# A change to a kernel

A Trainium2 kernel in raw Bass. Each change is traced through the code before it is run; then its result is given, and at the end why.

## The inputs

From the reference program:

~~~python
kernel_name = 'mk_gnn_resnorm_d4_gnn_r32_a03d55'
~~~

The reference program's inputs, by name, type and shape:

~~~text
x: float32 [3125, 64]
src: int32 [103125]
dst: int32 [103125]
edge_attr_64: float32 [103125, 64]
edge_weight: float32 [103125]
L0_gnn_W: float32 [64, 64]
L0_gnn_b: float32 [64]
L0_gnn_eps: float32 []
L1_gnn_qk_w: float32 [64, 64]
L1_gnn_qk_b: float32 [64]
L1_gnn_v_w: float32 [64, 64]
L1_gnn_v_b: float32 [64]
L1_gnn_o_w: float32 [64, 64]
L1_gnn_o_b: float32 [64]
L1_gnn_ln_g: float32 [64]
L1_gnn_ln_b: float32 [64]
L3_gnn_W_self: float32 [64, 64]
L3_gnn_b_self: float32 [64]
L3_gnn_W_self_high: float32 [64, 64]
L3_gnn_b_self_high: float32 [64]
L3_gnn_W_neigh: float32 [64, 64]
L3_gnn_b_neigh: float32 [64]
L3_gnn_W_neigh_high: float32 [64, 64]
L3_gnn_b_neigh_high: float32 [64]
L3_gnn_W_id: float32 [64, 64]
L3_gnn_b_id: float32 [64]
L3_gnn_w_att_low: float32 [1, 64]
L3_gnn_w_att_high: float32 [1, 64]
L3_gnn_w_att_mlp: float32 [1, 64]
L3_gnn_W_att: float32 [3, 3]
~~~

## The kernel

This version passes the check below. Parts that the changes do not touch are left out, as marked.

~~~python
from contextlib import ExitStack
import concourse.bass as bass
from concourse import mybir
P = 128
D = 64
NODES = 3125
EDGES = 103125
CHUNKS = -(-NODES // P)
NPAD = CHUNKS * P
LAST_NODES = NODES - (CHUNKS - 1) * P
FULL_TILES = EDGES // P
TILES = -(-EDGES // P)
TAIL_EDGES = EDGES - FULL_TILES * P
G = 8
GROUPS = -(-TILES // G)
LAST_TILES = TILES - (GROUPS - 1) * G
U = 4
ROUNDS = (GROUPS - 1) // U
# ... lines 19 to 24 left out
assert GROUPS == ROUNDS * U + 1 and TCOLS >= (GROUPS + 1) * G
GB = 9
WD = 42
# ... lines 28 to 43 left out
assert NG == BROUNDS * UB + 2 and NG % WB == 0 and NWB % WBUF == 0 and 3 * WD <= P
# ... lines 45 to 66 left out
def gnn_program(nc, ins, out):
    with ExitStack() as ctx:
        def sb(name, shape, dt=F32):
            return ctx.enter_context(nc.sbuf_tensor(name, shape, dt))
        def sem(name):
            return ctx.enter_context(nc.semaphore(name))
        qkv_table = nc.dram_tensor("qkv_table", [NPAD, 2 * D], F32, kind="Internal").ap()
        h0_table = nc.dram_tensor("h0_table", [NPAD, D], F32, kind="Internal").ap()
        h1_table = nc.dram_tensor("h1_table", [NPAD, D], F32, kind="Internal").ap()
        neigh_table = nc.dram_tensor("neigh_table", [NPAD, 2 * D], F32, kind="Internal").ap()
        weights_d = nc.dram_tensor("weight_matrix", [NG, P, CHUNKS * WD], F32, kind="Internal").ap()
# ... lines 78 to 114 left out
        idx = [sb(f"idx{k}", [P, max(G, GB)], I32) for k in range(U)]
        rows_g = ring(U, G, 2 * D + 1)
        attr = ring(U, G, D)
        msg = ring(U, G, D + 2)
        onehot = ring(U, G, P)
# ... lines 120 to 123 left out
        src_d, dst_d, w_d = ins["src"], ins["dst"], ins["edge_weight"]
# ... lines 125 to 136 left out
        def chained(dve, name):
            done, count = sem(f"{name}_chain"), [0]
            def link(instruction):
                count[0] += 1
                instruction.then_inc(done, 1)
                dve.wait_ge(done, count[0])
# ... lines 143 to 154 left out
        ld_edges, ld_w, ld_x, ld_base = sem("ld_edges"), sem("ld_w"), sem("ld_x"), sem("ld_base")
        cleared, consts, made = sem("cleared"), sem("consts"), sem("made")
        numbers_in, edges_t, edges_in, w_done, base0 = (sem("numbers_in"), sem("edges_t"), sem("edges_in"),
                                                        sem("w_done"), sem("base0"))
        counted = sem("counted")
        with ExitStack() as setup:
# ... lines 161 to 169 left out
            checks = setup_sb("checks", [1, 8])
# ... lines 171 to 175 left out
            with nc.Block() as block:
                @block.sync
                def _(sp):
# ... lines 179 to 185 left out
                    for n, (w, b) in enumerate(LINEAR):
                        sp.dma_start(w_stage[:, n, :], ins[w]).then_inc(ld_w, 16)
                        if b:
                            sp.dma_start(w_t[D:D + 1, n, :], ins[b].rearrange("(a d) -> a d", a=1)).then_inc(ld_w, 16)
                    full, last = node_rows(ins["x"])
# ... lines 191 to 195 left out
                def _(act):
# ... lines 197 to 208 left out
                    for n, name in enumerate(ROWS):
                        act.dma_start(rows[:, n, :], ins[name].partition_broadcast(P)).then_inc(ld_w, 16)
                    act.dma_start(w_att[:, :], ins["L3_gnn_W_att"].partition_broadcast(P)).then_inc(ld_w, 16)
                    act.dma_start(eps0[:, :], ins["L0_gnn_eps"].partition_broadcast(P)).then_inc(ld_w, 16)
# ... lines 213 to 232 left out
                def _(dve):
# ... lines 234 to 256 left out
                    dve.tensor_copy(src_idx[:, :], ps[:, PS_EDGE[0]:PS_EDGE[0] + TCOLS])
                    dve.tensor_scalar(src_c[:, :], ps[:, PS_EDGE[0]:PS_EDGE[0] + TCOLS], float(CENTRE), None,
                                      ALU.subtract).then_inc(edges_in, 1)
                    dve.wait_ge(edges_t, 2)
                    dve.tensor_copy(dst_g[:, :], ps[:, PS_EDGE[1]:PS_EDGE[1] + NG * GB]).then_inc(edges_in, 1)
                    dve.wait_ge(edges_t, 3)
                    link(dve.tensor_copy(weight[:, :], ps[:, PS_EDGE[2]:PS_EDGE[2] + TCOLS]))
                    link(dve.tensor_copy(w16[:, :], weight[:, :]))
                    link(dve.tensor_copy(w_hi[:, :], w16[:, :]))
                    link(dve.tensor_tensor(w_mid[:, :], weight[:, :], w_hi[:, :], ALU.subtract))
                    link(dve.tensor_scalar(w_mid[:, :], w_mid[:, :], MID, None, ALU.mult))
                    link(dve.tensor_reduce(wmax[:, 0:1], weight[:, :], AX_X, ALU.max))
                    link(dve.tensor_reduce(wmax[:, 1:2], weight[:, :], AX_X, ALU.min))
                    link(dve.tensor_scalar(wmax[:, 1:2], wmax[:, 1:2], -1.0, None, ALU.mult))
                    dve.tensor_tensor(wmax[:, 0:1], wmax[:, 0:1], wmax[:, 1:2], ALU.max).then_inc(edges_in, 1)
                    dve.wait_ge(ld_base, 5 * 16)
                    numbers, groups = firsts[0:1, 0:TILES], firsts[0:1, TILES:TILES + NG + 1]
                    link(dve.tensor_copy(numbers, first_dst[0:1, 0:TILES]))
                    dve.tensor_copy(groups, group_dst[0:1, 0:NG + 1]).then_inc(numbers_in, 1)
                    steps = stage_i[0:1, 0, :, :].rearrange("p b e -> p (b e)").bitcast(F32)
                    link(dve.tensor_tensor(steps[0:1, 0:TILES - 1], numbers[0:1, 1:TILES], numbers[0:1, 0:TILES - 1],
                                           ALU.subtract))
                    link(dve.tensor_reduce(checks[0:1, 0:1], steps[0:1, 0:TILES - 1], AX_X, ALU.min))
                    link(dve.tensor_scalar(checks[0:1, 4:5], checks[0:1, 0:1], 1.0, None, ALU.is_lt))
# ... lines 281 to 287 stand in the diff
                    link(dve.tensor_reduce(checks[0:1, 3:4], checks[0:1, 4:7], AX_X, ALU.max))
                    link(dve.tensor_copy(flag[:, :], checks[0:1, 3:4]))
                    group_cols = ps[:, PS_GROUP:PS_GROUP + NG].unsqueeze(2).broadcast_to([P, NG, GB])
                    by_group = dst_g[:, :].rearrange("p (g j) -> p g j", j=GB)
                    link(dve.tensor_tensor(by_group, by_group, group_cols, ALU.subtract))
                    link(dve.tensor_copy(dst_rel[:, :], ps[:, PS_EDGE[3]:PS_EDGE[3] + TCOLS]))
                    dve.wait_ge(w_done, 1)
                    dve.wait_ge(made, 3)
                    dve.tensor_copy(w_t[0:D, :, :], ps[0:D, PS_W:PS_W + 8 * D].rearrange("p (n d) -> p n d", d=D))
                    dve.tensor_copy(o_t[0:D, 0:D], ps[0:D, PS_W + BANK:PS_W + BANK + D])
                    link(dve.tensor_scalar(eps0_p1[:, :], eps0[:, :], 1.0, None, ALU.add))
                @block.tensor
                def _(pe):
                    def turn(n):
                        for b in range(TBLK):
                            t = pe.transpose(ps[:, PS_EDGE[n] + b * P:PS_EDGE[n] + (b + 1) * P],
                                             stage_f[:, n, b, :], ident[:, :])
                        t.then_inc(edges_t, 1)
                    pe.wait_ge(made, 1)
                    pe.wait_ge(numbers_in, 2)
                    turn(0)
                    turn(1)
                    turn(2)
                    pe.wait_ge(ld_w, LD_W)
# ... lines 312 to 325 left out
        def transpose_nodes(name):
            t_done, t_copied = sem(f"{name}_t_done"), sem(f"{name}_t_copied")
            banks = -(-CHUNKS // PER_BANK)
            with nc.Block() as block:
                @block.tensor
                def _(pe):
                    for c in range(CHUNKS):
                        t = pe.transpose(ps[0:D, c * P:(c + 1) * P], x[:, c, :], ident[:, :])
                        if c % PER_BANK == PER_BANK - 1 or c == CHUNKS - 1:
                            t.then_inc(t_done, 1)
                @block.scalar
                def _(act):
                    for b in range(banks):
                        end = min((b + 1) * BANK, NPAD)
                        act.wait_ge(t_done, b + 1)
                        nc.scalar.copy(x_t[0:D, b * BANK:end], ps[0:D, b * BANK:end]).then_inc(t_copied, 1)
                    act.wait_ge(t_copied, banks)
        pass_sems = {}
        def pass_sem(name):
            if name not in pass_sems:
                pass_sems[name] = sem(name)
            return pass_sems[name]
        def clear_pass_sems():
            with nc.Block() as block:
                @block.sync
                def _(sp):
                    with when(sp, GENERAL):
                        for s in pass_sems.values():
                            sp.sem_clear(s)
        def edge_pass(name, source, width, with_attr=False, weighted=False):
            gathered = [pass_sem(f"general_gathered{k}") for k in range(U)]
            attr_in = [pass_sem(f"general_attr_in{k}") for k in range(U)]
            tail_in = pass_sem("general_tail_in")
            staged, mm_done, onehot_in, hot, agg_free, added = (
                pass_sem("general_staged"), pass_sem("general_mm_done"), pass_sem("general_onehot_in"), pass_sem("general_hot"),
                pass_sem("general_agg_free"), pass_sem("general_added"))
            summed, msg_in, relu_in = pass_sem("general_summed"), pass_sem("general_msg_in"), pass_sem("general_relu_in")
            out_rows = D + 2 if with_attr else width
            lhs = msg if with_attr else rows_g
            def window_sums(b):
                return ps[0:out_rows, (b % 2) * G * P:(b % 2 + 1) * G * P]
            with nc.Block() as block:
                @block.gpsimd
                def _(pool):
                    with when(pool, GENERAL):
                        def stage(g, k):
                            pool.tensor_copy(idx[k][:, 0:G], src_idx[:, bass.ds(g * G, G)]).then_inc(staged, 1)
                        def gather(g, k):
                            for j in range(G):
                                pool.indirect_dma_start(rows_g[:, k, j, 0:width], None, source,
                                                        bass.IndirectOffsetOnAxis(ap=idx[k][:, j:j + 1], axis=0)
                                                        ).then_inc(gathered[k], 16)
                        stage(0, 0)
                        with pool.Fori(0, ROUNDS) as r:
                            for k in range(U):
                                g = r * U + k
                                pool.wait_ge(mm_done, g + 1)
                                pool.wait_ge(staged, g + 1)
                                stage(g + 1, (k + 1) % U)
# ... lines 385 to 388 left out
                if with_attr:
                    @block.sync
                    def _(sp):
                        with when(sp, GENERAL):
                            by_tile = ins["edge_attr_64"][0:FULL_TILES * P, :].rearrange("(t p) d -> p t d", p=P)
                            with sp.Fori(0, ROUNDS) as r:
                                for k in range(U):
                                    g = r * U + k
# ... lines 397 to 400 left out
                            sp.dma_start(attr[0:TAIL_EDGES, 0, LAST_TILES - 1, :],
                                         ins["edge_attr_64"][FULL_TILES * P:EDGES, :]).then_inc(tail_in, 16)
                            sp.wait_ge(tail_in, 16)
                            sp.dma_start(attr[:, 0, 0:LAST_TILES - 1, :], by_tile[:, (GROUPS - 1) * G:FULL_TILES, :]
                                         ).then_inc(attr_in[0], 16)
                    @block.scalar
                    def _(act):
                        with when(act, GENERAL):
                            act.sem_inc(msg_in, U)
                            def relu_group(g, k):
                                act.wait_ge(summed, g + 1)
                                act.wait_ge(mm_done, g + 1)
                                nc.scalar.activation(msg[:, k, :, 0:D], attr[:, k, :, :], ACT.Relu).then_inc(relu_in, 1)
                                act.wait_ge(relu_in, g + 1)
                                nc.scalar.copy(msg[:, k, :, D + 1:D + 2],
                                               weight[:, bass.ds(g * G, G)].unsqueeze(2)).then_inc(msg_in, 1)
                            with act.Fori(0, ROUNDS) as r:
                                for k in range(U):
                                    relu_group(r * U + k, k)
                            relu_group(GROUPS - 1, 0)
                @block.tensor
                def _(pe):
                    with when(pe, GENERAL):
                        pe.sem_inc(mm_done, 3)
                        def products(g, k, r, tiles):
                            if with_attr:
                                pe.wait_ge(msg_in, g + 1 + U)
                            else:
                                pe.wait_ge(gathered[k], (r + 1) * 16 * G)
                            pe.wait_ge(onehot_in, g + 1)
                            pe.wait_ge(agg_free, g + 1)
                            for j in range(tiles):
                                mm = pe.matmul(window_sums(k)[:, j * P:(j + 1) * P], lhsT=lhs[:, k, j, 0:out_rows],
                                               rhs=onehot[:, k, j, :], start=True, stop=True)
                            mm.then_inc(mm_done, 1)
                        with pe.Fori(0, ROUNDS) as r:
                            for k in range(U):
                                products(r * U + k, k, r, G)
                        products(GROUPS - 1, 0, ROUNDS, LAST_TILES)
                @block.vector
                def _(dve):
                    with when(dve, GENERAL):
                        dve.sem_inc(agg_free, 2)
                        def prepare(g, k, r):
                            if with_attr:
                                dve.wait_ge(gathered[k], (r + 1) * 16 * G)
                                dve.wait_ge(attr_in[k], (r + 1) * 16)
                                dve.tensor_tensor(attr[:, k, :, :], attr[:, k, :, :], rows_g[:, k, :, 0:D],
                                                  ALU.add).then_inc(summed, 1)
                            dve.wait_ge(mm_done, g + 1)
                            hot_k = onehot[:, k, :, :]
                            eq = dve.tensor_tensor(hot_k, iota[:, :].unsqueeze(1).broadcast_to([P, G, P]),
                                                   dst_rel[:, bass.ds(g * G, G)].unsqueeze(2).broadcast_to([P, G, P]),
                                                   ALU.is_equal)
                            if weighted:
                                eq.then_inc(hot, 1)
                                dve.wait_ge(hot, g + 1)
                                dve.tensor_tensor(hot_k, hot_k,
                                                  weight[:, bass.ds(g * G, G)].unsqueeze(2).broadcast_to([P, G, P]),
                                                  ALU.mult).then_inc(onehot_in, 1)
                            else:
                                eq.then_inc(onehot_in, 1)
                        def accumulate(g, k, tiles):
                            _, bases = nc.values_load_multi_w_load_instructions(
                                first_dst[0:1, bass.ds(g * G, tiles)], engines=DVE_ONLY, min_val=0,
                                max_val=NODES - 1, skip_runtime_bounds_check_because=IN_RANGE)
                            dve.wait_ge(mm_done, g + 4)
                            for j in range(tiles):
                                window = agg[0:out_rows, bass.ds(bases[j], P)]
                                add = dve.tensor_tensor(window, window, window_sums(k)[:, j * P:(j + 1) * P], ALU.add)
                                if j < tiles - 1:
                                    add.then_inc(added, 1)
                                    dve.wait_ge(added, g * (G - 1) + (j + 1))
                            add.then_inc(agg_free, 1)
                            dve.wait_ge(agg_free, g + 3)
                        prepare(0, 0, 0)
                        with dve.Fori(0, ROUNDS) as r:
                            for k in range(U):
                                g = r * U + k
                                k1 = (k + 1) % U
                                prepare(g + 1, k1, r + (k + 1) // U)
                                accumulate(g, k, G)
                        accumulate(GROUPS - 1, 0, LAST_TILES)
        def attention_pass(name, source):
            gathered = [pass_sem(f"general_gathered{k}") for k in range(U)]
            staged, mm_done, hot, agg_free, added = (
                pass_sem("general_staged"), pass_sem("general_mm_done"), pass_sem("general_hot"),
                pass_sem("general_agg_free"), pass_sem("general_added"))
            t_done, src_t_in, s_done, clipped, exped, probs_in = (
                pass_sem("general_t_done"), pass_sem("general_src_t_in"), pass_sem("general_s_done"), pass_sem("general_clipped"),
                pass_sem("general_exped"), pass_sem("general_probs_in"))
            ps_t = ps[:, 0:G * P]
            ps_s = ps[:, G * P:2 * G * P]
            ps_o = ps[0:D + 1, 2 * G * P:3 * G * P]
            with nc.Block() as block:
                @block.gpsimd
                def _(pool):
                    with when(pool, GENERAL):
                        def stage(g, k):
                            pool.tensor_copy(idx[k][:, 0:G], src_idx[:, bass.ds(g * G, G)]).then_inc(staged, 1)
                        def gather(g, k):
                            for j in range(G):
                                pool.indirect_dma_start(rows_g[:, k, j, 0:2 * D], None, source,
                                                        bass.IndirectOffsetOnAxis(ap=idx[k][:, j:j + 1], axis=0)
                                                        ).then_inc(gathered[k], 16)
                        stage(0, 0)
                        with pool.Fori(0, ROUNDS) as r:
                            for k in range(U):
                                g = r * U + k
                                pool.wait_ge(mm_done, g + 1)
                                pool.wait_ge(staged, g + 1)
                                stage(g + 1, (k + 1) % U)
                                gather(g, k)
                        pool.wait_ge(mm_done, GROUPS)
                        pool.wait_ge(staged, GROUPS)
                        gather(GROUPS - 1, 0)
                @block.tensor
                def _(pe):
                    with when(pe, GENERAL):
                        pe.sem_inc(mm_done, 3)
                        def turn(g, k, r):
                            pe.wait_ge(gathered[k], (r + 1) * 16 * G)
                            pe.wait_ge(src_t_in, g + 1)
                            for j in range(G):
                                t = pe.transpose(ps_t[:, j * P:(j + 1) * P], rows_g[:, k, j, 0:P], ident[:, :])
                            t.then_inc(t_done, 1)
                        def score(g):
                            _, bases = nc.values_load_multi_w_load_instructions(
                                first_dst[0:1, bass.ds(g * G, G)], engines=PE_ONLY, min_val=0,
                                max_val=NODES - 1, skip_runtime_bounds_check_because=IN_RANGE)
                            pe.wait_ge(src_t_in, g + 2)
                            pe.wait_ge(clipped, g + 1)
                            for j in range(G):
                                mm = pe.matmul(ps_s[:, j * P:(j + 1) * P], lhsT=src_t[:, j, :],
                                               rhs=qk_t[0:D, bass.ds(bases[j], P)], start=True, stop=True)
                            mm.then_inc(s_done, 1)
                        def products(g, k, tiles):
                            pe.wait_ge(probs_in, g + 1)
                            pe.wait_ge(agg_free, g + 1)
                            for j in range(tiles):
                                mm = pe.matmul(ps_o[:, j * P:(j + 1) * P], lhsT=rows_g[:, k, j, D:2 * D + 1],
                                               rhs=probs[:, j, :], start=True, stop=True)
                            mm.then_inc(mm_done, 1)
                        turn(0, 0, 0)
                        score(0)
                        with pe.Fori(0, ROUNDS) as r:
                            for k in range(U):
                                g = r * U + k
                                turn(g + 1, (k + 1) % U, r + (k + 1) // U)
# ... lines 550 to 567 left out
                def _(dve):
                    with when(dve, GENERAL):
# ... lines 570 to 599 left out
                        with dve.Fori(0, ROUNDS) as r:
                            for k in range(U):
                                g = r * U + k
                                dve.wait_ge(probs_in, g + 1)
                                clip(g + 1, (k + 1) % U)
                                accumulate(g, G)
                                pick(g + 1, (k + 1) % U)
                        accumulate(GROUPS - 1, LAST_TILES)
        def ring_memsets():
            ones_in = sem("ones_in")
# ... lines 610 to 616 left out
        def build_pass():
            onehot_src = build_sb("onehot_src", [P, 2 * BT, NPAD], F16)
            hot_dst = build_sb("hot_dst", [P, 2, GB, WD])
            cols = build_sb("cols", [P, 2, GB, 3, WD], F16)
# ... lines 621 to 623 left out
            w_out = build_sb("w_out", [P, 2, CHUNKS, WD])
            gathered = [sem(f"b_gathered{k}") for k in range(2)]
            attr_in = [sem(f"b_attr_in{k}") for k in range(2)]
            stored = [sem(f"b_stored{k}") for k in range(2)]
            staged, summed, msg_in, tail_in, relu_in, ones_b = (
                sem("b_staged"), sem("b_summed"), sem("b_msg_in"), sem("b_tail_in"), sem("b_relu_in"), sem("b_ones"))
            hot_in, cols_in, source_in, block_done, half_done = (
                sem("b_hot_in"), sem("b_cols_in"), sem("b_source_in"), sem("b_block_done"), sem("b_half_done"))
            hi_in, moved, w_free, agg_mm, agg_in = (
                sem("b_hi_in"), sem("b_moved"), sem("b_w_free"), sem("b_agg_mm"), sem("b_agg_in"))
            HALVES = ((0, HALF), (HALF, CHUNKS))
            area = ps[:, 0:CHUNKS * P].rearrange("p (c n) -> p c n", n=P)
            ps_agg = ps[0:D + 2, 7 * BANK:7 * BANK + WD]
            def parity_count(r, k):
                return r * (UB // 2) + k // 2 + 1
            with nc.Block() as block:
                @block.gpsimd
                def _(pool):
                    with when(pool, USUAL):
# ... lines 643 to 645 left out
                        def gather(g, k, tiles=GB):
# ... lines 647 to 649 left out
                            for j in range(tiles):
                                pool.indirect_dma_start(rows_b[:, k % 2, j, :], None, ins["x"],
                                                        bass.IndirectOffsetOnAxis(ap=idx[k % UB][:, j:j + 1], axis=0)
                                                        ).then_inc(gathered[k % 2], 16)
                        def add(r, k, rows_now, tiles=GB):
                            pool.wait_ge(gathered[k % 2], rows_now)
# ... lines 656 to 668 left out
                def _(sp):
                    with when(sp, USUAL):
                        by_tile = ins["edge_attr_64"][0:FULL_TILES * P, :].rearrange("(t p) d -> p t d", p=P)
# ... lines 672 to 689 left out
                        sp.dma_start(attr_b[0:TAIL_EDGES, 1, LAST_GB - 1, :],
                                     ins["edge_attr_64"][FULL_TILES * P:EDGES, :]).then_inc(tail_in, 16)
# ... lines 692 to 697 left out
                def _(act):
                    with when(act, USUAL):
# ... lines 700 to 716 left out
                        def take_hi(g, k, half_at, blocks_at):
                            act.wait_ge(w_free, g + 1)
                            act.wait_ge(half_done, half_at)
                            for h, (c0, c1) in enumerate(HALVES):
                                if h:
                                    act.wait_ge(block_done, blocks_at)
                                nc.scalar.copy(w_out[:, k % 2, c0:c1, :], area[:, c0:c1, WD:2 * WD]).then_inc(hi_in, 1)
# ... lines 724 to 736 left out
                def _(pe):
                    with when(pe, USUAL):
                        pe.sem_inc(block_done, 6)
                        pe.sem_inc(agg_mm, 2)
                        def products(g, k, b, tiles, last):
# ... lines 742 to 744 left out
                            for h, (c0, c1) in enumerate(HALVES):
                                if b == 0:
                                    pe.wait_ge(moved, 2 * g + 1 + h)
                                for j in range(tiles):
                                    rhs = cols[:, k % 2, b * BT + j, :, :]
                                    for c in range(c0, c1):
                                        mm = pe.matmul(area[:, c, 0:3 * WD],
# ... lines 752 to 777 left out
                def _(dve):
                    with when(dve, USUAL):
# ... lines 780 to 783 left out
                        def destinations(g, k):
                            dve.tensor_tensor(hot_dst[:, k % 2, :, :], iota[:, 0:WD].unsqueeze(1).broadcast_to([P, GB, WD]),
                                              dst_g[:, bass.ds(g * GB, GB)].unsqueeze(2).broadcast_to([P, GB, WD]),
# ... lines 787 to 794 left out
                        def move(g, k, base):
                            for h, (c0, c1) in enumerate(HALVES):
                                dve.wait_ge(hi_in, 2 * g + 1 + h)
                                dve.wait_ge(moved, 2 * g + 2 + h)
                                window = adj[:, c0:c1, bass.ds(base, WD)]
                                dve.tensor_tensor(window, window, area[:, c0:c1, 0:WD], ALU.add)
                                dve.scalar_tensor_tensor(w_out[:, k % 2, c0:c1, :], area[:, c0:c1, 2 * WD:3 * WD],
                                                         1.0 / MID, w_out[:, k % 2, c0:c1, :], ALU.mult, ALU.add
                                                         ).then_inc(moved, 1)
                        def add_sums(g, base):
                            dve.wait_ge(agg_mm, g + 3)
                            window = agg[0:D + 2, bass.ds(base, WD)]
# ... lines 807 to 833 left out
        def dense_attention():
            SR = 5
            LAG = 3
            s_done, clipped, exped, probs_in, sum_mm, sum_in = (
                sem("d1_s_done"), sem("d1_clipped"), sem("d1_exped"), sem("d1_probs_in"), sem("d1_sum_mm"),
                sem("d1_sum_in"))
# ... lines 840 to 909 left out
        def dense_weighted(name, nodes):
            loaded = [sem(f"{name}_loaded{k}") for k in range(WBUF)]
            mm_done, added, free = sem(f"{name}_mm_done"), sem(f"{name}_added"), sem(f"{name}_free")
            with ExitStack() as scope:
                wm = scope.enter_context(nc.sbuf_tensor(f"{name}_wm", [P, WBUF, WB, CHUNKS, WD], F32))
                ps_w = [ps[0:D, n * BANK:n * BANK + WB * WD] for n in range(WBUF)]
                with nc.Block() as block:
# ... lines 917 to 927 left out
                    def _(pe):
                        with when(pe, USUAL):
                            pe.sem_inc(mm_done, WBUF)
                            with pe.Fori(0, NWB // WBUF) as r:
                                for k in range(WBUF):
# ... lines 933 to 935 left out
                                    for c in range(CHUNKS):
                                        mm = pe.matmul(ps_w[k].rearrange("p (g n) -> p g n", n=WD),
# ... lines 938 to 941 left out
                    def _(dve):
                        with when(dve, USUAL):
                            dve.sem_inc(free, WBUF)
                            dve.sem_inc(added, 1)
                            with dve.Fori(0, NWB // WBUF) as r:
                                for k in range(WBUF):
# ... lines 948 to 952 left out
                                    for j in range(WB):
                                        dve.wait_ge(added, n * WB + j + 1)
                                        window = agg[0:D, bass.ds(bases[j], WD)]
                                        dve.tensor_tensor(window, window, ps_w[k][:, j * WD:(j + 1) * WD], ALU.add
# ... lines 957 to 959 left out
        def dense_neighbours():
            CR = 5
            EVEN, ODD = (CHUNKS + 1) // 2, CHUNKS // 2
            counts_a, counts_v, mm_done, out_in = sem("d4_counts_a"), sem("d4_counts_v"), sem("d4_mm"), sem("d4_out")
# ... lines 964 to 998 left out
                                for c in range(CHUNKS):
                                    if c % 2 == 0:
                                        pe.wait_ge(counts_a, b * EVEN + c // 2 + 1)
                                    else:
                                        pe.wait_ge(counts_v, b * ODD + c // 2 + 1)
                                    pe.matmul(ps[:, 0:w], lhsT=table[:, c, :], rhs=cf[:, c % CR, 0:w],
                                              start=(c == 0), stop=(c == CHUNKS - 1)).then_inc(mm_done, 1)
                            with pe.Fori(0, NDB) as b:
                                dests(b, DB)
                            dests(NDB, NPAD - NDB * DB)
        def layer_norm(dve, link, into, of, sqrt_in, sqrt_out, n, eps=LN_EPS):
            mean, var, rstd = stat[:, 1, :], stat[:, 2, :], stat[:, 3, :]
            link(dve.tensor_reduce(mean, of[:, :, :], AX_X, ALU.add))
            link(dve.tensor_scalar(mean, mean, 1.0 / D, None, ALU.mult))
            link(dve.tensor_tensor(of[:, :, :], of[:, :, :], over_features(mean), ALU.subtract))
            link(dve.tensor_tensor(y3[:, :, :], of[:, :, :], of[:, :, :], ALU.mult))
            link(dve.tensor_reduce(var, y3[:, :, :], AX_X, ALU.add))
            dve.tensor_scalar(var, var, 1.0 / D, eps, ALU.mult, ALU.add).then_inc(sqrt_in, 1)
            dve.wait_ge(sqrt_out, n + 1)
            link(dve.reciprocal(rstd, stat[:, 4, :]))
            link(dve.tensor_tensor(into[:, :, :], of[:, :, :], over_features(rstd), ALU.mult))
        def take_roots(act, sqrt_in, sqrt_out, count):
            for n in range(count):
                act.wait_ge(sqrt_in, n + 1)
                nc.scalar.activation(stat[:, 4, :], stat[:, 2, :], ACT.Sqrt).then_inc(sqrt_out, 1)
        ring_memsets()
        edge_pass("p0", ins["x"], D, with_attr=True)
        clear_pass_sems()
        build_pass()
        build.close()
        x_t = sb("x_t", [D + 1, NPAD])
        table = sb("table", [P, CHUNKS, 2 * D])
        h01 = sb("h01", [P, CHUNKS, D])
        y = sb("y", [P, CHUNKS, D])
        y2 = sb("y2", [P, CHUNKS, D])
        y3 = sb("y3", [P, CHUNKS, D])
        layer0 = ExitStack()
        h_t = layer0.enter_context(nc.sbuf_tensor("h_t", [D + 1, NPAD], F32))
        bias_ones = sem("bias_ones")
        with nc.Block() as block:
            @block.vector
            def _(dve):
                dve.memset(x_t[D:D + 1, :], 1.0).then_inc(bias_ones, 1)
                dve.memset(h_t[D:D + 1, :], 1.0).then_inc(bias_ones, 1)
                dve.wait_ge(bias_ones, 2)
        transpose_nodes("x0")
        h_in, mm0, sq_in, sq_out, deg_in, deg_out = (sem("h_in"), sem("mm0"), sem("n0_sq_in"), sem("n0_sq_out"),
                                                     sem("deg_in"), sem("deg_out"))
        PS_DEG = 4 * BANK
        with nc.Block() as block:
            @block.vector
            def _(dve):
                link = chained(dve, "n0")
                dve.scalar_tensor_tensor(h_t[0:D, :], x_t[0:D, :], eps0_p1[0:D, 0:1], agg[0:D, 0:NPAD],
# ... lines 1053 to 1086 left out
        def to_table(name, slot, relu_norm, dram):
            lin, lin_in, written = sem(f"{name}_lin"), sem(f"{name}_lin_in"), sem(f"{name}_written")
# ... lines 1089 to 1120 left out
        transpose_nodes("x1")
        to_table("qkv", W_QK, False, qkv_table)
        qt_done, qt_in = sem("qt_done"), sem("qt_in")
        with nc.Block() as block:
            @block.tensor
            def _(pe):
                for b in range(-(-NPAD // BANK)):
                    end = min((b + 1) * BANK, NPAD)
                    pe.matmul(ps[0:D, b * BANK:end], lhsT=w_t[:, W_QK, :], rhs=x_t[:, b * BANK:end],
                              start=True, stop=True).then_inc(qt_done, 1)
            @block.scalar
            def _(act):
                for b in range(-(-NPAD // BANK)):
                    end = min((b + 1) * BANK, NPAD)
                    act.wait_ge(qt_done, b + 1)
                    nc.scalar.copy(qk_t[0:D, b * BANK:end], ps[0:D, b * BANK:end]).then_inc(qt_in, 1)
                act.wait_ge(qt_in, -(-NPAD // BANK))
        v_in = sem("v_in")
        with nc.Block() as block:
            @block.vector
            def _(dve):
                dve.memset(qk_t[0:D, NPAD:AGG], 0.0).then_inc(v_in, 1)
                dve.memset(qk_t[D:P, :], 0.0).then_inc(v_in, 1)
                dve.memset(v_one[:, :, D:D + 1], 1.0).then_inc(v_in, 1)
                dve.tensor_copy(v_one[:, :, 0:D], table[:, :, D:2 * D]).then_inc(v_in, 1)
                dve.wait_ge(v_in, 4)
        attention_pass("p1", qkv_table)
        clear_pass_sems()
        dense_attention()
        layer1.close()
        mm1, sq1_in, sq1_out, num_in, h0_in, h0_written = (sem("mm1"), sem("n1_sq_in"), sem("n1_sq_out"),
                                                           sem("num_in"), sem("h0_in"), sem("h0_written"))
        with nc.Block() as block:
            @block.tensor
            def _(pe):
                for c in range(CHUNKS):
                    t = pe.matmul(ps[:, c * P:c * P + D + 1], lhsT=agg[0:D + 1, c * P:(c + 1) * P], rhs=o_t[:, :],
                                  start=True, stop=True)
                t.then_inc(mm1, 1)
            @block.vector
            def _(dve):
                link = chained(dve, "n1")
                view = ps[:, 0:NPAD].rearrange("p (c d) -> p c d", d=P)
                den = stat[:, 5, :]
                dve.wait_ge(mm1, 1)
                link(dve.tensor_scalar(den, view[:, :, D], 1e-3, None, ALU.max))
                link(dve.reciprocal(den, den))
                link(dve.tensor_tensor(y[:, :, :], view[:, :, 0:D], over_features(den), ALU.mult))
                link(dve.tensor_tensor(y[:, :, :], y[:, :, :], over_chunks(rows[:, R_OB, :]), ALU.add))
                link(dve.tensor_tensor(y[:, :, :], y[:, :, :], x[:, :, :], ALU.add))
                layer_norm(dve, link, y, y, sq1_in, sq1_out, 0)
                link(dve.tensor_tensor(y[:, :, :], y[:, :, :], over_chunks(rows[:, R_LNG, :]), ALU.mult))
                link(dve.tensor_tensor(y[:, :, :], y[:, :, :], over_chunks(rows[:, R_LNB, :]), ALU.add))
                link(dve.tensor_tensor(y[:, :, :], y[:, :, :], x[:, :, :], ALU.add))
                layer_norm(dve, link, x, y, sq1_in, sq1_out, 1)
                dve.tensor_tensor(y2[:, :, :], x[:, :, :], over_features(norm2[:, :]), ALU.mult).then_inc(h0_in, 1)
                link(dve.memset(agg[:, :], 0.0))
            @block.scalar
            def _(act):
                take_roots(act, sq1_in, sq1_out, 2)
            @block.sync
            def _(sp):
                sp.wait_ge(h0_in, 1)
                sp.dma_start(h0_table.rearrange("(c p) d -> p c d", p=P), y2[:, :, :]).then_inc(h0_written, 16)
                sp.wait_ge(h0_written, 16)
        def agg_by_node(pe, done, features):
            for c in range(CHUNKS):
                t = pe.transpose(ps[:, c * P:c * P + features], agg[0:features, c * P:(c + 1) * P],
                                 ident[0:features, 0:features])
            t.then_inc(done, 1)
        edge_pass("p2", h0_table, D, weighted=True)
        clear_pass_sems()
        dense_weighted("d2", y2)
        turned2, h1_in, h1_written = sem("turned2"), sem("h1_in"), sem("h1_written")
        with nc.Block() as block:
            @block.tensor
            def _(pe):
                agg_by_node(pe, turned2, D)
            @block.vector
            def _(dve):
                link = chained(dve, "n2")
                dve.wait_ge(turned2, 1)
                view = ps[:, 0:NPAD].rearrange("p (c d) -> p c d", d=P)[:, :, 0:D]
                link(dve.tensor_tensor(y[:, :, :], view, over_features(norm2[:, :]), ALU.mult))
                dve.tensor_tensor(y2[:, :, :], y[:, :, :], over_features(norm2[:, :]), ALU.mult).then_inc(h1_in, 1)
                link(dve.tensor_tensor(h01[:, :, :], x[:, :, :], y[:, :, :], ALU.add))
                link(dve.memset(agg[:, :], 0.0))
            @block.sync
            def _(sp):
                sp.wait_ge(h1_in, 1)
                sp.dma_start(h1_table.rearrange("(c p) d -> p c d", p=P), y2[:, :, :]).then_inc(h1_written, 16)
                sp.wait_ge(h1_written, 16)
        edge_pass("p3", h1_table, D, weighted=True)
        clear_pass_sems()
        dense_weighted("d3", y2)
        turned3, sq3_in, sq3_out = sem("turned3"), sem("n3_sq_in"), sem("n3_sq_out")
        with nc.Block() as block:
            @block.tensor
            def _(pe):
                agg_by_node(pe, turned3, D)
            @block.vector
            def _(dve):
                link = chained(dve, "n3")
                dve.wait_ge(turned3, 1)
                view = ps[:, 0:NPAD].rearrange("p (c d) -> p c d", d=P)[:, :, 0:D]
                link(dve.tensor_tensor(y[:, :, :], view, over_features(norm2[:, :]), ALU.mult))
                link(dve.tensor_tensor(y[:, :, :], y[:, :, :], h01[:, :, :], ALU.add))
                link(dve.scalar_tensor_tensor(y[:, :, :], y[:, :, :], 1.0 / 3.0, x[:, :, :], ALU.mult, ALU.add))
                layer_norm(dve, link, x, y, sq3_in, sq3_out, 0)
                link(dve.memset(agg[:, :], 0.0))
            @block.scalar
            def _(act):
                take_roots(act, sq3_in, sq3_out, 1)
        transpose_nodes("x3")
        to_table("neigh", W_NEIGH, True, neigh_table)
        edge_pass("p4", neigh_table, 2 * D)
        clear_pass_sems()
        dense_neighbours()
        low = sb("low", [P, 3, CHUNKS, D])
        own, own_in = sem("own"), sem("own_in")
        with nc.Block() as block:
            @block.tensor
            def _(pe):
                for n in range(3):
                    if n:
                        pe.wait_ge(own_in, n)
                    for c in range(CHUNKS):
                        t = pe.matmul(ps[:, c * D:(c + 1) * D], lhsT=x_t[:, c * P:(c + 1) * P],
                                      rhs=w_t[:, W_SELF + n, :], start=True, stop=True)
                    t.then_inc(own, 1)
            @block.scalar
            def _(act):
                for n in range(3):
                    act.wait_ge(own, n + 1)
                    nc.scalar.activation(low[:, n, :, :], ps[:, 0:CHUNKS * D].rearrange("p (c d) -> p c d", d=D),
                                         ACT.Relu).then_inc(own_in, 1)
                act.wait_ge(own_in, 3)
        turned4, sq4_in, sq4_out, logits_in, sig_in, shifted, expd, out_in, written = (
            sem("turned4"), sem("n4_sq_in"), sem("n4_sq_out"), sem("logits_in"), sem("sig_in"), sem("shifted"),
            sem("expd"), sem("out_in"), sem("out_written"))
        with nc.Block() as block:
            @block.tensor
# ... lines 1263 to 1337 left out
~~~

## The check

Each version is built for the chip and then run in the instruction-level simulator with its race detector on. The run must end, and the outputs must be finite and agree with the reference within bounds. A version can fail by a data race, a semaphore race, a deadlock, NaN or inf, wrong values, a read of memory that it has not written, or a refusal by the build. The simulator fills memory that was never written with NaN and refuses most reads of bytes that still belong to an earlier tile.

## Change 1, to the kernel above

~~~diff
--- before.py
+++ after.py
@@ -281,7 +281,7 @@
                     dve.wait_ge(numbers_in, 4)
                     link(dve.tensor_tensor(steps[0:1, 0:NG], groups[0:1, 1:NG + 1], groups[0:1, 0:NG], ALU.subtract))
                     link(dve.tensor_reduce(checks[0:1, 1:2], steps[0:1, 0:NG], AX_X, ALU.max))
-                    link(dve.tensor_scalar(checks[0:1, 5:6], checks[0:1, 1:2], float(WD - 1), None, ALU.is_gt))
+                    link(dve.tensor_scalar(checks[0:1, 5:6], checks[0:1, 1:2], 1.0, None, ALU.is_gt))
                     dve.wait_ge(edges_t, 6)
                     link(dve.tensor_reduce(checks[0:1, 2:3], ps[0:1, PS_WMAX:PS_WMAX + P], AX_X, ALU.max))
                     link(dve.tensor_scalar(checks[0:1, 6:7], checks[0:1, 2:3], W_MAX, None, ALU.is_gt))
~~~

### Trace

1. The diff has one hunk. In the setup block on VectorE, `checks[0:1, 5:6]` becomes `checks[0:1, 1:2] > 1.0` where it was `> float(WD - 1)`, that is 41.0. Same buffers, same `link` chain, same engine, only the fp32 immediate differs. No semaphore, bank or shape moves.

2. Is the operand legal? `is_gt` with a scalar 1.0 has the form of `ALU.is_lt` with 1.0 on `checks[0:1, 4:5]`. `checks[0:1, 1:2]` is written by the linked `tensor_reduce` just before, so the link's wait orders the read.

3. What value does the compare meet? `steps` is the difference of first destinations of successive groups of GB * P = 9 * 128 = 1152 edges. 103125 / 3125 = 33 edges per node, so about 90 groups cover 3125 nodes, about 35 nodes a step. The largest step exceeds 1, so column 5 becomes 1.0. The max over `checks[0:1, 4:7]` is then 1.0 and `flag` is 1.

4. What does the flag select? Its load and the definitions of GENERAL and USUAL are left out. By the names, a set check selects GENERAL: `edge_pass` and `attention_pass` run, `build_pass` and the dense passes skip. Both branches add to `agg`, and the later blocks read `agg` in either case. The open question is whether the general branch is sound by itself.

5. Counts: FULL_TILES = 805, TILES = 806, TAIL_EDGES = 85, GROUPS = 101, LAST_TILES = 6, ROUNDS = 25. 101 = 25 * 4 + 1 agrees with the assert.

6. Can `edge_pass` overwrite `idx` or `rows_g` in flight? `pe.sem_inc(mm_done, 3)` starts it at 3. Pool at g = 0 waits for 1, stages group 1 into `idx[1]`; at g = 3 it waits for 4, so products 0 are done before `idx[0]` is restaged for group 4. At g = 50 it waits for 51, products 0..47 done, and `idx[3]` was last used by group 47. A product without `with_attr` waits `gathered[k] >= (r + 1) * 16 * G`, and in p0 VectorE's `prepare` waits for it: the full 128 per round, so all eight gathers have landed, as the Trainium skill's DMA page requires of a completion count. The slot's next gather follows the previous product. The call of `gather` itself stands in left-out lines.

7. `onehot`: `prepare(g)` waits `mm_done >= g + 1`, so products g - 3 are done, and slot k last held g - 4. In the weighted passes the multiply waits `hot >= g + 1`, closing the read after `eq`. The last call is `prepare(100, 0, 25)`, waiting for 26 * 128 = 3328, which 26 groups on slot 0 supply.

8. PSUM: the sums of one group take 8 * 128 * 4 = 4096 bytes, two banks; halves alternate by k % 2. With `agg_free` starting at 2, product g waits `g + 1`, so accumulations through g - 2 are done: the half is free. VectorE reads group g's half after `mm_done >= g + 4`, while TensorE writes the other half, in other banks. The Trainium skill's PSUM page makes bank × quadrant the unit, so there is no collision. Each product stands alone with `start=True`, so clearing bits within a bank loses no sum.

9. `accumulate`: overlapping windows need order. `added` is waited at g * 7 + j + 1; group 0 gives 1..7, group 50 gives 351..357, the last 701..705. The last add is covered by `agg_free >= g + 3`; for g = 100 that is 103 = 2 + 101. No stall arises.

10. p0 extra: `relu_group` waits `summed` and `mm_done >= g + 1`, so `msg[k]` from g - 4 is free; `relu_in` then `msg_in` order the products at g + 5, with the initial 4. The tail group leaves old finite values in `attr` rows 85..127 of slot 0, which groups 0..96 wrote. The padding destinations and the ones column are filled in left-out lines.

11. Are counts reused stale? Each pass is followed by `clear_pass_sems()` under GENERAL, in its own Block, so the next pass begins at zero. In `attention_pass`, Pool keeps the same `mm_done` and `staged` waits; `ps_t`, `ps_s` and `ps_o` use banks 0-1, 2-3 and 4-5. Most of its VectorE half is left out and is not guessed at.

12. Values: the general branch sums in fp32 with a 128-wide window per tile, where a tile advances about 4 nodes, so no destination falls outside it. Finding: the edit redirects the run to the slower branch without altering what it computes. The riskiest new access is the restaging of `idx` and `rows_g`, closed by `pool.wait_ge(mm_done, g + 1)`. The forecast is a pass, with residual doubt on left-out attention lines and run time.

Verdict before the run: it passes the check (chance of passing: 81 in 100).

### Result

The version deadlocked.

~~~text
DeadlockException: Deadlock detected!
simulate(): machine quiescent with 6 timeline(s) still parked — deadlock:
  The program has branches, so an instruction said to be still to come may never run.
  Core 0: PL is stuck at I-4690 (DMACopy, kernel.py:503): it waits for descriptor-ring space: Sem118 is 384 and must be >= 3584.
  Core 0: SP is stuck at I-5777 (EventSemaphore, just before kernel.py:146): barrier_Pool_Activation_PE_DVE_SP_release (Sem97) is 0 and must be >= 1. PL I-5780 (EventSemaphore) would add 4, but comes 55 instructions after I-4690, where PL is stuck; 18 more instructions would add to it.
  Core 0: PE is stuck at I-4961 (EventSemaphore, just before kernel.py:525): general_gathered2 (Sem117) is 400 and must be >= 512. PL I-4687 (DMACopy, kernel.py:503) adds 16 on each pass of its loop, and PL is stuck in that loop at I-4690; 31 more instructions would add to it.
  Core 0: ACT is stuck at I-5265 (EventSemaphore, just before kernel.py:560): general_t_done (Sem174) is 14 and must be >= 15. PE I-4880 (Matmult, kernel.py:525) adds 1 on each pass of its loop, and PE is stuck in that loop at I-4961; 3 more instructions would add to it.
  Core 0: DVE is stuck at I-5421 (TensorScalarPtr, kernel.py:578): general_s_done (Sem176) is 15 and must be >= 16. PE I-4949 (Matmult, kernel.py:534) adds 1 on each pass of its loop, and PE is stuck in that loop at I-4961; 3 more instructions would add to it.
~~~

## Trying a fix

Pool stops in a gather at kernel.py:503, waiting for descriptor-ring space: Sem118 is 384 and must be >= 3584. Sem117 is `general_gathered2`, so Sem118 is likely `general_gathered3`. One pass adds 25 * 16 * 8 = 3200 to it; 3200 + 384 = 3584. The ring's target thus includes p0, whereas `clear_pass_sems()` zeroed the semaphore before `attention_pass`, whose three rounds gave 384. Pool cannot issue, so TensorE stays at 400 of 512 and the others follow. The 1.0 threshold set this off by entering GENERAL, where the clear runs. A repair can keep gather completions cumulative across passes and offset their waits, in `edge_pass` and `attention_pass` alike. Fresh semaphores for each pass would also serve, but spend more of the 256 on the core, of which some are reserved.

~~~diff
--- before.py
+++ after.py
@@ -342,4 +342,7 @@
                     act.wait_ge(t_copied, banks)
         pass_sems = {}
+        passes = [0]
+        def gathered_before():
+            return [passes[0] * 16 * G * (ROUNDS + (1 if k == 0 else 0)) for k in range(U)]
         def pass_sem(name):
             if name not in pass_sems:
@@ -351,7 +354,10 @@
                 def _(sp):
                     with when(sp, GENERAL):
-                        for s in pass_sems.values():
-                            sp.sem_clear(s)
+                        for key, s in pass_sems.items():
+                            if "gathered" not in key:
+                                sp.sem_clear(s)
+            passes[0] += 1
         def edge_pass(name, source, width, with_attr=False, weighted=False):
+            before = gathered_before()
             gathered = [pass_sem(f"general_gathered{k}") for k in range(U)]
             attr_in = [pass_sem(f"general_attr_in{k}") for k in range(U)]
@@ -427,5 +433,5 @@
                                 pe.wait_ge(msg_in, g + 1 + U)
                             else:
-                                pe.wait_ge(gathered[k], (r + 1) * 16 * G)
+                                pe.wait_ge(gathered[k], (r + 1) * 16 * G + before[k])
                             pe.wait_ge(onehot_in, g + 1)
                             pe.wait_ge(agg_free, g + 1)
@@ -444,5 +450,5 @@
                         def prepare(g, k, r):
                             if with_attr:
-                                dve.wait_ge(gathered[k], (r + 1) * 16 * G)
+                                dve.wait_ge(gathered[k], (r + 1) * 16 * G + before[k])
                                 dve.wait_ge(attr_in[k], (r + 1) * 16)
                                 dve.tensor_tensor(attr[:, k, :, :], attr[:, k, :, :], rows_g[:, k, :, 0:D],
@@ -483,4 +489,5 @@
                         accumulate(GROUPS - 1, 0, LAST_TILES)
         def attention_pass(name, source):
+            before = gathered_before()
             gathered = [pass_sem(f"general_gathered{k}") for k in range(U)]
             staged, mm_done, hot, agg_free, added = (
@@ -520,5 +527,5 @@
                         pe.sem_inc(mm_done, 3)
                         def turn(g, k, r):
-                            pe.wait_ge(gathered[k], (r + 1) * 16 * G)
+                            pe.wait_ge(gathered[k], (r + 1) * 16 * G + before[k])
                             pe.wait_ge(src_t_in, g + 1)
                             for j in range(G):
~~~

The gather semaphores now keep their totals, so the ring's targets can be met, and each wait adds what earlier passes left: 3328 per pass on slot 0, 3200 on the others. The last pass ends at 16640 on slot 0. No semaphore is added. The remaining risks are a left-out wait on `gathered` without the offset, a limit on semaphore values, and a fault in the later general passes that the deadlock hid. Chance of passing: 77 in 100.

The patched version passed the check.

The run confirms that keeping the gather counts and offsetting their waits removes the deadlock, and no later general pass failed; the patched version was not run on a chip. It cures the fault and gives up only the reset of four counters. That p0 issues all its gathers rests on left-out lines. "Fresh semaphores for each pass would also serve" is untried.

## Why change 1 failed

The rule is read from the message and its numbers: ring space is awaited as a cumulative count on the completion semaphore of an earlier DMA, here another slot's than the stuck gather's, and a clear does not restart that count. The fault was latent: while the flag kept GENERAL from running, neither these gathers nor `sp.sem_clear(s)` ran. How a chip awaits ring space was not run, so harm there is unclear.

The trace in hindsight. Step 11 went wrong. It took the clear as the line that closes stale counts: "so the next pass begins at zero". That holds for the waits written in the kernel, such as `pe.wait_ge(gathered[k], (r + 1) * 16 * G)`. It was assumed without checking that nothing else counts on these semaphores.

The printed code shows that `gathered[k]` is the completion semaphore of Pool's `indirect_dma_start` and that `pass_sems` holds it. Asking which other party relies on it, namely the reclaiming of descriptor-ring space, would have exposed the clear.

Step 12 then rested on the branch being sound and named `idx` restaging as the riskiest access. Step 4's reading of the flag is borne out by the message.

To carry over. Check each semaphore that a clear resets, above all when a change makes a dormant branch run: if Pool-issued DMAs increment it and a later pass reuses it, the wait for ring space may still count from before the clear.
